# Modulated linear-attention block with gated channel mix over 16 samples

A Trainium2 kernel in raw Bass, and a series of changes to it. Each change is traced through the code, then its result is given.

The kernel pushes 16 samples of 256 by 128 through five pipeline stages, so that step `t` works on samples `t` to `t - 4` and prepares sample `t + 1`. Each engine calls its own `step` through `steps`, which unrolls the first and last steps in Python and runs the middle ones in a `Fori` loop of two steps per trip. The Tensor engine fills eight PSUM banks, the Scalar and Vector engines evacuate and normalise, the Pool engine does small elementwise work and the final add, and SP moves data by DMA. Semaphores that grow over the whole run order everything: `need` waits for a count computed from the sample number and caps it only when that count is a Python integer. Several buffers have two slots chosen by `off % 2`, the parity of the step.

## The inputs

The reference program's inputs, by name, type and shape:

~~~text
L0_attn_x: float32 [16, 256, 128]
L0_attn_Wq: float32 [128, 128]
L0_attn_bq: float32 [128]
L0_attn_Wk: float32 [128, 128]
L0_attn_bk: float32 [128]
L0_attn_Wv: float32 [128, 128]
L0_attn_bv: float32 [128]
L0_attn_Wo: float32 [128, 128]
L0_attn_bo: float32 [128]
L0_attn_W1: float32 [128, 512]
L0_attn_b1: float32 [512]
L0_attn_W2: float32 [512, 128]
L0_attn_b2: float32 [128]
L0_attn_g1: float32 [128]
L0_attn_beta1: float32 [128]
L0_attn_g2: float32 [128]
L0_attn_beta2: float32 [128]
L0_ffn_W_r: float32 [128, 128]
L0_ffn_W_k: float32 [128, 128]
L0_ffn_W_v: float32 [128, 128]
L0_ffn_mu_r: float32 [128]
L0_ffn_mu_k: float32 [128]
L0_c: float32 [16, 128]
L0_wmod: float32 [128, 768]
~~~

## The kernel

This version passes the check below.

~~~python
from contextlib import ExitStack
import numpy as np
import concourse.bass as bass
from concourse import mybir
F32 = mybir.dt.float32
BF16 = mybir.dt.bfloat16
ALU = mybir.AluOpType
ACT = mybir.ActivationFunctionType
S, L, D = 16, 256, 128
NC = L // 128
H, DH = 16, 8
FF = 4
EPS_ATTN = 1e-6
EPS_LN = 1e-5
STEPS_DEEP = 4
CA, CB, SA, SB = range(4)
BV_ROW, G_ROW, GB_ROW, GATE_ROW = range(4)
ROWS = ("bq", "g1", "beta1", "b1", "mu_r", "mu_k")
def build(nc, a, out, scratch):
    with ExitStack() as ctx:
        def sb(name, shape, dt=F32):
            return ctx.enter_context(nc.sbuf_tensor(name, shape, dt))
        def sem(name):
            return ctx.enter_context(nc.semaphore(name))
        banks = [ctx.enter_context(nc.psum_tensor(f"bank{i}", [128, 512], F32)) for i in range(8)]
        wq, wk, wv, wo = (sb(n, [128, D]) for n in ("wq", "wk", "wv", "wo"))
        w1 = sb("w1", [128, FF * 128])
        w2 = sb("w2", [128, FF, D])
        wmod = sb("wmod", [128, 6 * D])
        mix_w = sb("mix_w", [128, 3, D])
        mix_wT = sb("mix_wT", [128, 3 * D])
        ident = sb("ident", [128, 128])
        ones = sb("ones", [128, 1])
        headmask = sb("headmask", [128, H, DH])
        power = sb("power", [128, NC])
        eps = sb("eps", [128, NC])
        ones3 = sb("ones3", [3, L], BF16)
        neg1 = sb("neg1", [128, 1])
        c_in = sb("c_in", [S, D])
        tanh_c = sb("tanh_c", [128, S])
        silu2 = sb("silu2", [128, S])
        siluT = sb("siluT", [128, S])
        modT = sb("modT", [128, 4 * S])
        vec_rows = sb("vec_rows", [8, 128])
        vec_cols = sb("vec_cols", [128, 8])
        row_in = sb("row_in", [S, 3, D])
        gate_sign = sb("gate_sign", [S, 2, D])
        gate_pos = sb("gate_pos", [S, 2, D])
        gate_size = sb("gate_size", [S, 2, D])
        gates = sb("gates", [S, 2, D])
        mod_rows = sb("mod_rows", [S, 4, D])
        bias3 = sb("bias3", [3, 4, D])
        part_hi = sb("part_hi", [3, 4, D], BF16)
        part_mid = sb("part_mid", [3, 4, D], BF16)
        part_lo = sb("part_lo", [3, 4, D], BF16)
        rest1 = sb("rest1", [3, 4, D])
        rest2 = sb("rest2", [3, 4, D])
        pick1 = sb("pick1", [3, 4, D])
        pick2 = sb("pick2", [3, 4, D])
        bias_parts = sb("bias_parts", [3, 4, D], BF16)
        x_all = sb("x_all", [128, S * NC, D])
        bv_row = [sb(f"bv_row{p}", [128, D]) for p in range(2)]
        gm_rows = [sb(f"gm_rows{p}", [128, 3, D]) for p in range(2)]
        n1 = [sb(f"n1_{p}", [128, NC, D]) for p in range(2)]
        hT = [sb(f"hT{p}", [128, L]) for p in range(2)]
        exp_k = sb("exp_k", [128, NC, D])
        k_sb = sb("k_sb", [128, NC, D])
        exp_q = sb("exp_q", [128, L])
        qT = sb("qT", [128, L])
        a_sb = sb("a_sb", [128, D + 1])
        wv_mod = sb("wv_mod", [128, D])
        ksum = a_sb[:, D:D + 1]
        kv_raw = sb("kv_raw", [128, D])
        kvs = sb("kvs", [128, D + H])
        den = sb("den", [128, NC, H])
        rden = sb("rden", [128, NC, H])
        att = sb("att", [128, NC, D])
        attT = sb("attT", [128, L])
        ny = sb("ny", [128, NC, D])
        x1T = sb("x1T", [128, L])
        hid = sb("hid", [128, FF, L])
        z1 = sb("z1", [128, NC, D])
        xb = sb("xb", [128, NC, D])
        x2 = [sb(f"x2_{p}", [128, NC, D]) for p in range(2)]
        n3 = sb("n3", [128, NC, D])
        h2T = sb("h2T", [128, 1 + L])
        diff = sb("diff", [128, L])
        xrT = sb("xrT", [128, L])
        xkT = sb("xkT", [128, L])
        tanh_r = sb("tanh_r", [128, NC, D])
        relu_k = sb("relu_k", [128, L])
        ksqT = sb("ksqT", [128, L])
        wv_gate = sb("wv_gate", [128, D])
        prod = sb("prod", [128, NC, D])
        out_sb = sb("out_sb", [128, NC, D])
        NORMS = ("n1", "ny", "z", "n3")
        stats = {n: sb(f"stats_{n}", [128, NC, 6]) for n in NORMS}
        mv = {n: sb(f"mv_{n}", [128, NC, 2]) for n in NORMS}
        vare = {n: sb(f"vare_{n}", [128, NC]) for n in NORMS}
        rstd = {n: sb(f"rstd_{n}", [128, NC]) for n in NORMS}
        x_in = [sem(f"x_in{i}") for i in range(4)]
        c_loaded, wmod_loaded, vec_loaded, kq_loaded = map(sem, ("c_loaded", "wmod_loaded", "vec_loaded", "kq_loaded"))
        wvo_loaded, w1_loaded, w2_loaded, mix_loaded = map(sem, ("wvo_loaded", "w1_loaded", "w2_loaded", "mix_loaded"))
        row_loaded, bias_loaded, rows_stored = map(sem, ("row_loaded", "bias_loaded", "rows_stored"))
        bv_in = [sem(f"bv_in{p}") for p in range(2)]
        gm_in = [sem(f"gm_in{p}") for p in range(2)]
        stored = sem("stored")
        const_pool, const_dve = sem("const_pool"), sem("const_dve")
        pe_setup, act_setup, dve_setup = sem("pe_setup"), sem("act_setup"), sem("dve_setup")
        parts = sem("parts")
        (hT_mm, u_mm, x1T_mm, v_mm, k_mm, q_mm, attT_mm, w1a_mm, w1b_mm, h2T_mm, y_mm, aks_mm, z_mm, r_mm,
         kk_mm, kv_mm) = map(sem, ("hT_mm u_mm x1T_mm v_mm k_mm q_mm attT_mm w1a_mm w1b_mm h2T_mm y_mm aks_mm "
                                   "z_mm r_mm kk_mm kv_mm").split())
        (hT_ok, x1T_ok, expk_ok, expq_ok, attT_ok, hida_ok, hidb_ok, h2T_ok, a_ok, tanh_ok, reluk_ok) = map(
            sem, "hT_ok x1T_ok expk_ok expq_ok attT_ok hida_ok hidb_ok h2T_ok a_ok tanh_ok reluk_ok".split())
        (n1_ok, ny_ok, n3_ok, k_ok, q_ok, wvm_ok, kvr_ok, den_ok, rden_ok, att_ok, z1_ok, x2_ok, mix_ok,
         prod_ok) = map(sem, ("n1_ok ny_ok n3_ok k_ok q_ok wvm_ok kvr_ok den_ok rden_ok att_ok z1_ok x2_ok mix_ok "
                              "prod_ok").split())
        stats_ok = {n: sem(f"stats_ok_{n}") for n in NORMS}
        mv_ok = {n: sem(f"mv_ok_{n}") for n in NORMS}
        s16_ok, kv_ok, xb_ok, diff_ok, ksq_ok, wvg_ok, out_ok = map(
            sem, "s16_ok kv_ok xb_ok diff_ok ksq_ok wvg_ok out_ok".split())
        vare_ok = {n: sem(f"vare_ok_{n}") for n in NORMS}
        rstd_ok = {n: sem(f"rstd_ok_{n}") for n in NORMS}
        x_dram = a["x"].rearrange("s (c p) d -> p (s c) d", p=128)
        out_dram = out.rearrange("s (c p) d -> s p c d", p=128)
        def chunked(bank):
            return bank[:, 0:NC * D].rearrange("p (c d) -> p c d", c=NC)
        def steps(eng, step):
            for t in range(STEPS_DEEP + 1):
                step(0, t)
            with eng.Fori(STEPS_DEEP // 2, S // 2 - 1) as j:
                for off in (1, 2):
                    step(j, off)
            for t in range(S - 1, S + STEPS_DEEP):
                step(0, t)
        def live(j, off):
            return not isinstance(j, int) or 0 <= off < S
        def need(eng, signal, count, most=S):
            if isinstance(count, int):
                count = min(count, most)
                if count <= 0:
                    return
            eng.wait_ge(signal, count)
        block = ctx.enter_context(nc.Block())
        @block.sync
        def _(sp):
            sp.dma_start(x_all[:, 0:NC, :], x_dram[:, 0:NC, :]).then_inc(x_in[0], 16)
            sp.dma_start(wmod[:, :], a["wmod"]).then_inc(wmod_loaded, 16)
            sp.dma_start(wk[:, :], a["Wk"]).then_inc(kq_loaded, 16)
            sp.dma_start(wq[:, :], a["Wq"]).then_inc(kq_loaded, 16)
            sp.dma_start(x_all[:, NC:2 * NC, :], x_dram[:, NC:2 * NC, :]).then_inc(x_in[1], 16)
            sp.dma_start(wv[:, :], a["Wv"]).then_inc(wvo_loaded, 16)
            sp.dma_start(wo[:, :], a["Wo"]).then_inc(wvo_loaded, 16)
            sp.dma_start(x_all[:, 2 * NC:4 * NC, :], x_dram[:, 2 * NC:4 * NC, :]).then_inc(x_in[2], 16)
            sp.dma_start(w1[:, :], a["W1"]).then_inc(w1_loaded, 16)
            sp.dma_start(w2[:, :, :], a["W2"].rearrange("(f p) d -> p f d", p=128)).then_inc(w2_loaded, 16)
            for i, name in enumerate(("W_r", "W_k", "W_v")):
                sp.dma_start(mix_w[:, i, :], a[name]).then_inc(mix_loaded, 16)
            sp.dma_start(x_all[:, 4 * NC:, :], x_dram[:, 4 * NC:, :]).then_inc(x_in[3], 16)
            sp.wait_ge(dve_setup, 8)
            sp.dma_start(scratch, mod_rows[:, :, :]).then_inc(rows_stored, 16)
            sp.wait_ge(rows_stored, 16)
            def load_bv(j, off):
                if not live(j, off):
                    return
                s, p = 2 * j + off, off % 2
                need(sp, kvr_ok, s - 1)
                sp.dma_start(bv_row[p][:, :], scratch[bass.ds(s, 1), BV_ROW, :].broadcast_to([128, D])).then_inc(bv_in[p], 16)
            def load_gm(j, off):
                if not live(j, off):
                    return
                s, p = 2 * j + off, off % 2
                need(sp, wvg_ok, s - 1)
                sp.dma_start(gm_rows[p][:, :, :],
                             scratch[bass.ds(s, 1), G_ROW:, :].broadcast_to([128, 3, D])).then_inc(gm_in[p], 16)
            def store(j, off):
                if not live(j, off):
                    return
                s = 2 * j + off
                need(sp, out_ok, s + 1)
                sp.dma_start(out_dram[bass.ds(s, 1), :, :, :].squeeze(0), out_sb[:, :, :]).then_inc(stored, 16)
            load_bv(0, 0)
            def step(j, off):
                load_bv(j, off + 1)
                store(j, off - 4)
                load_gm(j, off - 1)
            steps(sp, step)
            sp.wait_ge(stored, 16 * S)
        @block.scalar
        def _(act):
            act.dma_start(c_in[:, :], a["c"]).then_inc(c_loaded, 16)
            for i, name in enumerate(("g1", "beta1", "mu_r", "mu_k")):
                act.dma_start(vec_rows[i:i + 1, :], a[name].rearrange("(a d) -> a d", a=1)).then_inc(vec_loaded, 16)
            act.dma_start(vec_rows[4:8, :], a["b1"].rearrange("(a d) -> a d", d=128)).then_inc(vec_loaded, 16)
            for i, name in enumerate(("bk", "bq", "bo", "b2")):
                act.dma_start(bias3[:, i, :], a[name].rearrange("(a d) -> a d", a=1).broadcast_to([3, D])).then_inc(bias_loaded, 16)
            for i, name in enumerate(("g2", "beta2", "bv")):
                act.dma_start(row_in[:, i, :], a[name].rearrange("(a d) -> a d", a=1).broadcast_to([S, D])).then_inc(row_loaded, 16)
            act.wait_ge(pe_setup, 1)
            nc.scalar.activation(tanh_c[:, :], banks[0][:, 0:S], ACT.Tanh, scale=0.5).then_inc(act_setup, 1)
            act.wait_ge(pe_setup, 2)
            nc.scalar.activation(vec_cols[:, :], banks[5][:, 0:8], ACT.Copy).then_inc(act_setup, 1)
            act.wait_ge(pe_setup, 6)
            nc.scalar.activation(mix_wT[:, :], banks[7][:, 0:3 * D], ACT.Copy).then_inc(act_setup, 1)
            act.wait_ge(act_setup, 2)
            def col(i):
                return vec_cols[:, i:i + 1]
            g1_col, beta1_col = col(0), col(1)
            act.wait_ge(dve_setup, 3)
            def step(j, off):
                t = 2 * j + off
                sa, sb_, sd, sc = t, t - 1, t - 2, t - 3
                if live(j, off):
                    need(act, y_mm, sa - 1)
                    need(act, hT_mm, sa + 1)
                    nc.scalar.activation(hT[off % 2][:, :], banks[0][:, 0:L], ACT.Identity,
                                         scale=modT[:, bass.ds(CA * S + t, 1)],
                                         bias=modT[:, bass.ds(SA * S + t, 1)]).then_inc(hT_ok, 1)
                if live(j, off - 2):
                    need(act, x1T_mm, sd + 1)
                    nc.scalar.activation(x1T[:, :], banks[2][:, 0:L], ACT.Identity, scale=g1_col,
                                         bias=beta1_col).then_inc(x1T_ok, 1)
                if live(j, off):
                    need(act, k_mm, sa + 1)
                    nc.scalar.activation(exp_k[:, :, :], chunked(banks[4]), ACT.Exp, bias=neg1[:, :]).then_inc(expk_ok, 1)
                    need(act, q_mm, sa + 1)
                    nc.scalar.activation(exp_q[:, :], banks[5][:, 0:L], ACT.Exp, bias=neg1[:, :]).then_inc(expq_ok, 1)
                if live(j, off - 1):
                    need(act, attT_mm, sb_ + 1)
                    nc.scalar.activation(attT[:, :], banks[0][:, 0:L], ACT.Copy).then_inc(attT_ok, 1)
                if live(j, off - 2):
                    need(act, w1a_mm, sd + 1)
                    for f in range(FF):
                        if f == 2:
                            need(act, w1b_mm, sd + 1)
                        last = nc.scalar.activation(hid[:, f, :], banks[7 if f < 2 else 6][:, (f % 2) * L:(f % 2 + 1) * L],
                                                    ACT.Relu, bias=col(4 + f))
                        if f % 2:
                            last.then_inc(hidb_ok if f == 3 else hida_ok, 1)
                if live(j, off - 3):
                    need(act, h2T_mm, sc + 1)
                    nc.scalar.activation(h2T[:, 1:1 + L], banks[2][:, 0:L], ACT.Identity,
                                         scale=modT[:, bass.ds(CB * S + sc, 1)],
                                         bias=modT[:, bass.ds(SB * S + sc, 1)]).then_inc(h2T_ok, 1)
                if live(j, off):
                    need(act, aks_mm, sa + 1)
                    nc.scalar.activation(a_sb[:, :], banks[3][:, 0:D + 1], ACT.Copy).then_inc(a_ok, 1)
                if live(j, off - 3):
                    need(act, r_mm, sc + 1)
                    nc.scalar.activation(tanh_r[:, :, :], chunked(banks[5]), ACT.Tanh, scale=0.5).then_inc(tanh_ok, 1)
                    need(act, kk_mm, sc + 1)
                    nc.scalar.activation(relu_k[:, :], banks[7][:, 0:L], ACT.Relu).then_inc(reluk_ok, 1)
            steps(act, step)
        @block.gpsimd
        def _(pool):
            nc.gpsimd.memset(ident[:, :], 0.0).then_inc(const_pool, 1)
            nc.gpsimd.memset(headmask[:, :, :], 1.0).then_inc(const_pool, 1)
            pool.wait_ge(const_pool, 2)
            nc.gpsimd.affine_select(out=ident[:, :], in_=ident[:, :], compare_op=ALU.not_equal, fill=1.0, base=0,
                                    pattern=[[-1, 128]], channel_multiplier=1).then_inc(const_pool, 1)
            nc.gpsimd.affine_select(out=headmask[:, :, :], in_=headmask[:, :, :], compare_op=ALU.is_ge, fill=0.0,
                                    base=0, pattern=[[-DH, H], [0, DH]], channel_multiplier=1).then_inc(const_pool, 1)
            pool.wait_ge(const_pool, 4)
            nc.gpsimd.affine_select(out=headmask[:, :, :], in_=headmask[:, :, :], compare_op=ALU.is_ge, fill=0.0,
                                    base=DH - 1, pattern=[[DH, H], [0, DH]], channel_multiplier=-1).then_inc(const_pool, 1)
            pool.wait_ge(const_pool, 5)
            pool.wait_ge(const_dve, 6)
            def norm_scale(name, count):
                need(pool, mv_ok[name], count)
                nc.gpsimd.tensor_tensor(vare[name][:, :], mv[name][:, :, 1], eps[:, :], ALU.add).then_inc(vare_ok[name], 1)
                need(pool, vare_ok[name], count)
                nc.gpsimd.tensor_tensor(rstd[name][:, :], vare[name][:, :], power[:, :], ALU.pow).then_inc(rstd_ok[name], 1)
            norm_scale("n1", 1)
            def step(j, off):
                t = 2 * j + off
                sa, sb_, sd, sc, se = t, t - 1, t - 2, t - 3, t - 4
                if live(j, off - 4):
                    need(pool, stored, 16 * se, 16 * S)
                    need(pool, prod_ok, se + 1)
                    nc.gpsimd.tensor_tensor(out_sb[:, :, :], x2[off % 2][:, :, :], prod[:, :, :],
                                            ALU.add).then_inc(out_ok, 1)
                if live(j, off - 3):
                    norm_scale("n3", sc + 1)
                if live(j, off + 1):
                    norm_scale("n1", sa + 2)
                if live(j, off - 3):
                    need(pool, h2T_ok, sc + 1)
                    nc.gpsimd.tensor_tensor(diff[:, :], h2T[:, 1:1 + L], h2T[:, 0:L], ALU.subtract).then_inc(diff_ok, 1)
                if live(j, off - 1):
                    norm_scale("ny", sb_ + 1)
                if live(j, off):
                    need(pool, a_ok, sa + 1)
                    nc.gpsimd.tensor_tensor(kvs[:, D:D + H], headmask[:, :, 0], ksum[:, 0:1].broadcast_to([128, H]),
                                            ALU.mult).then_inc(s16_ok, 1)
                if live(j, off - 2):
                    need(pool, x2_ok, sd)
                    need(pool, gm_in[off % 2], 16 * (j + (off - 2) // 2 + 1), 16 * S)
                    nc.gpsimd.tensor_tensor(xb[:, :, :], x_all[:, bass.ds(NC * sd, NC), :],
                                            gm_rows[off % 2][:, GB_ROW - 1:GB_ROW, :].broadcast_to([128, NC, D]),
                                            ALU.add).then_inc(xb_ok, 1)
                if live(j, off):
                    need(pool, kvr_ok, sa + 1)
                    nc.gpsimd.tensor_tensor(kvs[:, 0:D], kv_raw[:, :], headmask[:, :, :].rearrange("p h d -> p (h d)"),
                                            ALU.mult).then_inc(kv_ok, 1)
                if live(j, off - 2):
                    norm_scale("z", sd + 1)
                if live(j, off - 3):
                    need(pool, reluk_ok, sc + 1)
                    nc.gpsimd.tensor_tensor(ksqT[:, :], relu_k[:, :], relu_k[:, :], ALU.mult).then_inc(ksq_ok, 1)
                    nc.gpsimd.tensor_tensor(wv_gate[:, :], mix_wT[:, 2 * D:3 * D], gm_rows[(off - 3) % 2][:, GATE_ROW - 1, :],
                                            ALU.mult).then_inc(wvg_ok, 1)
            pool.wait_ge(act_setup, 3)
            steps(pool, step)
        @block.vector
        def _(dve):
            nc.vector.memset(ones[:, :], 1.0).then_inc(const_dve, 1)
            nc.vector.memset(neg1[:, :], -1.0).then_inc(const_dve, 1)
            nc.vector.memset(ones3[:, :], 1.0).then_inc(const_dve, 1)
            nc.vector.memset(h2T[:, 0:1], 0.0).then_inc(const_dve, 1)
            nc.vector.memset(eps[:, :], EPS_LN).then_inc(const_dve, 1)
            nc.vector.memset(power[:, :], -0.5).then_inc(const_dve, 1)
            def norm_stats(name, source):
                for c in range(NC):
                    last = nc.vector.bn_stats(stats[name][:, c, :], source(c))
                last.then_inc(stats_ok[name], 1)
            def norm_mv(name):
                for c in range(NC):
                    last = nc.vector.bn_aggr(mv[name][:, c, :], stats[name][:, c, :])
                last.then_inc(mv_ok[name], 1)
            def normalise(name, dest, source, count, signal):
                need(dve, rstd_ok[name], count)
                for c in range(NC):
                    last = nc.vector.tensor_scalar(dest[:, c, :], source(c), mv[name][:, c, 0:1], rstd[name][:, c:c + 1],
                                                   ALU.subtract, ALU.mult)
                last.then_inc(signal, 1)
            def x_chunk(j, off):
                return lambda c: x_all[:, bass.ds(NC * (2 * j + off) + c, 1), :].squeeze(1)
            dve.wait_ge(x_in[0], 16)
            norm_stats("n1", x_chunk(0, 0))
            dve.wait_ge(stats_ok["n1"], 1)
            norm_mv("n1")
            dve.wait_ge(act_setup, 1)
            nc.vector.scalar_tensor_tensor(silu2[:, :], tanh_c[:, :], 1.0, banks[0][:, 0:S], ALU.add, ALU.mult).then_inc(dve_setup, 1)
            normalise("n1", n1[0], x_chunk(0, 0), 1, n1_ok)
            dve.wait_ge(dve_setup, 1)
            nc.vector.tensor_scalar(siluT[:, :], silu2[:, :], 0.5, None, ALU.mult).then_inc(dve_setup, 1)
            dve.wait_ge(bias_loaded, 64)
            dve.wait_ge(const_pool, 5)
            nc.vector.tensor_scalar(bias3[:, 0:2, :], bias3[:, 0:2, :], 1.0, None, ALU.add).then_inc(parts, 1)
            dve.wait_ge(parts, 1)
            nc.vector.tensor_copy(part_hi[:, :, :], bias3[:, :, :]).then_inc(parts, 1)
            dve.wait_ge(parts, 2)
            nc.vector.tensor_tensor(rest1[:, :, :], bias3[:, :, :], part_hi[:, :, :], ALU.subtract).then_inc(parts, 1)
            dve.wait_ge(parts, 3)
            nc.vector.tensor_copy(part_mid[:, :, :], rest1[:, :, :]).then_inc(parts, 1)
            dve.wait_ge(parts, 4)
            nc.vector.tensor_tensor(rest2[:, :, :], rest1[:, :, :], part_mid[:, :, :], ALU.subtract).then_inc(parts, 1)
            dve.wait_ge(parts, 5)
            nc.vector.tensor_copy(part_lo[:, :, :], rest2[:, :, :]).then_inc(parts, 1)
            nc.vector.tensor_scalar(pick1[:, :, :], part_hi[:, :, :], ident[0:3, 0:1], None, ALU.mult).then_inc(parts, 1)
            dve.wait_ge(parts, 7)
            nc.vector.scalar_tensor_tensor(pick2[:, :, :], part_mid[:, :, :], ident[0:3, 1:2], pick1[:, :, :], ALU.mult,
                                           ALU.add).then_inc(parts, 1)
            dve.wait_ge(parts, 8)
            nc.vector.scalar_tensor_tensor(bias_parts[:, :, :], part_lo[:, :, :], ident[0:3, 2:3], pick2[:, :, :], ALU.mult,
                                           ALU.add).then_inc(parts, 1)
            dve.wait_ge(pe_setup, 3)
            nc.vector.tensor_scalar(modT[:, 0:2 * S], banks[1][:, 0:2 * S], 1.0, None, ALU.add)
            nc.vector.tensor_copy(modT[:, 2 * S:4 * S], banks[1][:, 2 * S:4 * S]).then_inc(dve_setup, 1)
            def gate_rows():
                dve.wait_ge(pe_setup, 4)
                dve.wait_ge(row_loaded, 48)
                raw = banks[2][0:S, 0:2 * D].rearrange("p (k d) -> p k d", k=2)
                nc.vector.tensor_scalar(gate_sign[:, :, :], raw, 0.0, 2.0, ALU.is_ge, ALU.mult)
                nc.vector.tensor_scalar(gate_pos[:, :, :], raw, 0.25, None, ALU.max).then_inc(dve_setup, 1)
                dve.wait_ge(dve_setup, 4)
                nc.vector.scalar_tensor_tensor(gate_size[:, :, :], raw, -1.0, gate_pos[:, :, :], ALU.mult,
                                               ALU.max).then_inc(dve_setup, 1)
                dve.wait_ge(dve_setup, 5)
                nc.vector.scalar_tensor_tensor(gates[:, :, :], gate_sign[:, :, :], -1.0, gate_size[:, :, :], ALU.add,
                                               ALU.mult).then_inc(dve_setup, 1)
                dve.wait_ge(dve_setup, 6)
                nc.vector.tensor_tensor(mod_rows[:, G_ROW, :], gates[:, 0, :], row_in[:, 0, :], ALU.mult)
                nc.vector.tensor_tensor(mod_rows[:, GB_ROW, :], gates[:, 0, :], row_in[:, 1, :], ALU.mult)
                nc.vector.tensor_scalar(mod_rows[:, GATE_ROW, :], gates[:, 1, :], 0.5, None, ALU.mult).then_inc(dve_setup, 1)
                dve.wait_ge(pe_setup, 5)
                nc.vector.tensor_tensor(mod_rows[:, BV_ROW, :], banks[3][0:S, 0:D], row_in[:, 2, :], ALU.add).then_inc(dve_setup, 1)
            gate_rows()
            def step(j, off):
                t = 2 * j + off
                sa, sb_, sd, sc, se = t, t - 1, t - 2, t - 3, t - 4
                u = banks[1][:, 0:NC * (D + H)].rearrange("p (c e) -> p c e", c=NC)
                y = chunked(banks[1])
                z = chunked(banks[6])
                if live(j, off - 3):
                    need(dve, rstd_ok["z"], sc + 1)
                    for c in range(NC):
                        last = nc.vector.scalar_tensor_tensor(z1[:, c, :], z[:, c, :], mv["z"][:, c, 0:1],
                                                              gm_rows[(off - 3) % 2][:, G_ROW - 1, :], ALU.subtract, ALU.mult)
                    last.then_inc(z1_ok, 1)
                if live(j, off - 1):
                    need(dve, u_mm, sb_ + 1)
                    nc.vector.tensor_scalar(den[:, :, :], u[:, :, D:D + H], EPS_ATTN, None, ALU.add).then_inc(den_ok, 1)
                if live(j, off - 3):
                    need(dve, z1_ok, sc + 1)
                    need(dve, xb_ok, sc + 1)
                    need(dve, out_ok, sc - 1)
                    for c in range(NC):
                        last = nc.vector.scalar_tensor_tensor(x2[(off - 3) % 2][:, c, :], z1[:, c, :], rstd["z"][:, c:c + 1],
                                                              xb[:, c, :], ALU.mult, ALU.add)
                    last.then_inc(x2_ok, 1)
                if live(j, off - 1):
                    need(dve, den_ok, sb_ + 1)
                    nc.vector.reciprocal(rden[:, :, :], den[:, :, :]).then_inc(rden_ok, 1)
                    need(dve, rden_ok, sb_ + 1)
                    for c in range(NC):
                        last = nc.vector.tensor_tensor(att[:, c, :].rearrange("p (h d) -> p h d", h=H),
                                                       u[:, c, 0:D].rearrange("p (h d) -> p h d", h=H),
                                                       rden[:, c, :].unsqueeze(2).broadcast_to([128, H, DH]), ALU.mult)
                    last.then_inc(att_ok, 1)
                if live(j, off - 3):
                    need(dve, x2_ok, sc + 1)
                    norm_stats("n3", lambda c: x2[(off - 3) % 2][:, c, :])
                    need(dve, stats_ok["n3"], sc + 1)
                if live(j, off - 4):
                    need(dve, v_mm, se + 1)
                    need(dve, out_ok, se)
                    nc.vector.scalar_tensor_tensor(prod[:, :, :], tanh_r[:, :, :], 1.0, chunked(banks[3]), ALU.add,
                                                   ALU.mult).then_inc(prod_ok, 1)
                if live(j, off - 3):
                    norm_mv("n3")
                if live(j, off + 1):
                    if isinstance(j, int) and off < 4:
                        dve.wait_ge(x_in[(1, 2, 2, 3)[off]], 16)
                    norm_stats("n1", x_chunk(j, off + 1))
                    need(dve, stats_ok["n1"], sa + 2)
                if live(j, off):
                    need(dve, expk_ok, sa + 1)
                    nc.vector.scalar_tensor_tensor(k_sb[:, :, :], exp_k[:, :, :], 1.0, chunked(banks[4]), ALU.min,
                                                   ALU.max).then_inc(k_ok, 1)
                if live(j, off + 1):
                    norm_mv("n1")
                if live(j, off - 3):
                    need(dve, h2T_mm, sc)
                    normalise("n3", n3, lambda c: x2[(off - 3) % 2][:, c, :], sc + 1, n3_ok)
                if live(j, off):
                    need(dve, expq_ok, sa + 1)
                    nc.vector.scalar_tensor_tensor(qT[:, :], exp_q[:, :], 1.0, banks[5][:, 0:L], ALU.min,
                                                   ALU.max).then_inc(q_ok, 1)
                    need(dve, kv_mm, sa)
                    nc.vector.tensor_scalar(wv_mod[:, :], wv[:, :], modT[:, bass.ds(CA * S + t, 1)], None,
                                            ALU.mult).then_inc(wvm_ok, 1)
                if live(j, off - 1):
                    need(dve, y_mm, sb_ + 1)
                    norm_stats("ny", lambda c: y[:, c, :])
                    need(dve, stats_ok["ny"], sb_ + 1)
                if live(j, off + 1):
                    need(dve, aks_mm, sa)
                    normalise("n1", n1[(off + 1) % 2], x_chunk(j, off + 1), sa + 2, n1_ok)
                if live(j, off - 1):
                    norm_mv("ny")
                if live(j, off - 1):
                    normalise("ny", ny, lambda c: y[:, c, :], sb_ + 1, ny_ok)
                if live(j, off - 3):
                    need(dve, diff_ok, sc + 1)
                    nc.vector.scalar_tensor_tensor(xrT[:, :], diff[:, :], vec_cols[:, 2:3], h2T[:, 0:L], ALU.mult, ALU.add)
                    nc.vector.scalar_tensor_tensor(xkT[:, :], diff[:, :], vec_cols[:, 3:4], h2T[:, 0:L], ALU.mult,
                                                   ALU.add).then_inc(mix_ok, 1)
                if live(j, off - 2):
                    need(dve, z_mm, sd + 1)
                    norm_stats("z", lambda c: z[:, c, :])
                    need(dve, stats_ok["z"], sd + 1)
                if live(j, off):
                    need(dve, kv_mm, sa + 1)
                    need(dve, a_ok, sa + 1)
                    need(dve, bv_in[off % 2], 16 * (j + off // 2 + 1), 16 * S)
                    nc.vector.scalar_tensor_tensor(kv_raw[:, :], bv_row[off % 2][:, :], ksum[:, 0:1], banks[3][:, 0:D],
                                                   ALU.mult, ALU.add).then_inc(kvr_ok, 1)
                if live(j, off - 2):
                    norm_mv("z")
            dve.wait_ge(act_setup, 2)
            dve.wait_ge(wvo_loaded, 32)
            steps(dve, step)
        @block.tensor
        def _(pe):
            pe.wait_ge(const_pool, 5)
            pe.wait_ge(c_loaded, 16)
            nc.tensor.transpose(banks[0][:, 0:S], c_in[:, :], ident[0:S, 0:S]).then_inc(pe_setup, 1)
            pe.wait_ge(vec_loaded, 80)
            nc.tensor.transpose(banks[5][:, 0:8], vec_rows[:, :], ident[0:8, 0:8]).then_inc(pe_setup, 1)
            pe.wait_ge(dve_setup, 2)
            pe.wait_ge(wmod_loaded, 16)
            for i, chunk in enumerate((1, 4, 0, 3)):
                last = nc.tensor.matmul(banks[1][:, i * S:(i + 1) * S], wmod[:, chunk * D:(chunk + 1) * D], siluT[:, :],
                                        start=True, stop=True)
            last.then_inc(pe_setup, 1)
            for i, chunk in enumerate((2, 5)):
                last = nc.tensor.matmul(banks[2][0:S, i * D:(i + 1) * D], siluT[:, :], wmod[:, chunk * D:(chunk + 1) * D],
                                        start=True, stop=True)
            last.then_inc(pe_setup, 1)
            pe.wait_ge(dve_setup, 3)
            pe.wait_ge(wvo_loaded, 32)
            nc.tensor.matmul(banks[3][0:S, 0:D], modT[:, SA * S:(SA + 1) * S], wv[:, :], start=True, stop=True).then_inc(pe_setup, 1)
            pe.wait_ge(mix_loaded, 48)
            for i in range(3):
                last = nc.tensor.transpose(banks[7][:, i * D:(i + 1) * D], mix_w[:, i, :], ident[:, :])
            last.then_inc(pe_setup, 1)
            pe.wait_ge(kq_loaded, 32)
            pe.wait_ge(w1_loaded, 16)
            pe.wait_ge(w2_loaded, 16)
            pe.wait_ge(parts, 9)
            pe.wait_ge(act_setup, 3)
            wrT, wkT = mix_wT[:, 0:D], mix_wT[:, D:2 * D]
            def transpose_in(bank, tile, signal):
                for c in range(NC):
                    last = nc.tensor.transpose(bank[:, c * 128:(c + 1) * 128], tile[:, c, :], ident[:, :])
                last.then_inc(signal, 1)
            def bias_into(bank, i):
                nc.tensor.matmul(chunked(bank), ones3[:, 0:128], bias_parts[:, i:i + 1, :].broadcast_to([3, NC, D]),
                                 start=True, stop=False)
            def residual_into(bank, tileT, c):
                return nc.tensor.matmul(bank[:, c * D:(c + 1) * D], tileT[:, c * 128:(c + 1) * 128], ident[:, :],
                                        start=False, stop=False, is_transpose=RES_TRANSPOSE)
            def feed_forward_out(f0, f1):
                for f in range(f0, f1):
                    for c in range(NC):
                        last = nc.tensor.matmul(banks[6][:, c * D:(c + 1) * D], hid[:, f, c * 128:(c + 1) * 128], w2[:, f, :],
                                                start=False, stop=(f == FF - 1 and c == NC - 1))
                return last
            def step(j, off):
                t = 2 * j + off
                sa, sb_, sd, sc, se = t, t - 1, t - 2, t - 3, t - 4
                if live(j, off):
                    need(pe, n1_ok, sa + 1)
                    need(pe, attT_ok, sa - 1)
                    transpose_in(banks[0], n1[off % 2], hT_mm)
                if live(j, off - 1):
                    need(pe, q_ok, sb_ + 1)
                    need(pe, s16_ok, sb_ + 1)
                    need(pe, kv_ok, sb_ + 1)
                    need(pe, ny_ok, sb_)
                    for c in range(NC):
                        last = nc.tensor.matmul(banks[1][:, c * (D + H):(c + 1) * (D + H)], qT[:, c * 128:(c + 1) * 128],
                                                kvs[:, :], start=True, stop=True)
                    last.then_inc(u_mm, 1)
                if live(j, off - 2):
                    need(pe, ny_ok, sd + 1)
                    need(pe, h2T_ok, sd - 1)
                    transpose_in(banks[2], ny, x1T_mm)
                if live(j, off - 4):
                    need(pe, ksq_ok, se + 1)
                    need(pe, wvg_ok, se + 1)
                    need(pe, kvr_ok, se + 4)
                    for c in range(NC):
                        last = nc.tensor.matmul(banks[3][:, c * D:(c + 1) * D], ksqT[:, c * 128:(c + 1) * 128], wv_gate[:, :],
                                                start=True, stop=True)
                    last.then_inc(v_mm, 1)
                if live(j, off):
                    need(pe, hT_ok, sa + 1)
                    need(pe, k_ok, sa)
                    bias_into(banks[4], 0)
                    for c in range(NC):
                        last = nc.tensor.matmul(banks[4][:, c * D:(c + 1) * D], hT[off % 2][:, c * 128:(c + 1) * 128],
                                                wk[:, :], start=False, stop=(c == NC - 1))
                    last.then_inc(k_mm, 1)
                    need(pe, q_ok, sa)
                    need(pe, tanh_ok, sa - 3)
                    nc.tensor.matmul(banks[5][:, 0:L], bias_parts[:, 1, :], ones3[:, :], start=True, stop=False)
                    nc.tensor.matmul(banks[5][:, 0:L], wq[:, :], hT[off % 2][:, :], start=False, stop=True).then_inc(q_mm, 1)
                if live(j, off - 1):
                    need(pe, att_ok, sb_ + 1)
                    need(pe, hT_ok, sb_ + 2)
                    transpose_in(banks[0], att, attT_mm)
                if live(j, off - 2):
                    need(pe, x1T_ok, sd + 1)
                    need(pe, hida_ok, sd)
                    need(pe, reluk_ok, sd - 1)
                    for f in range(2):
                        last = nc.tensor.matmul(banks[7][:, f * L:(f + 1) * L], w1[:, f * 128:(f + 1) * 128], x1T[:, :],
                                                start=True, stop=True)
                    last.then_inc(w1a_mm, 1)
                    need(pe, z1_ok, sd)
                    for f in range(2):
                        last = nc.tensor.matmul(banks[6][:, f * L:(f + 1) * L], w1[:, (2 + f) * 128:(3 + f) * 128],
                                                x1T[:, :], start=True, stop=True)
                    last.then_inc(w1b_mm, 1)
                if live(j, off - 3):
                    need(pe, n3_ok, sc + 1)
                    need(pe, x1T_ok, sc + 2)
                    transpose_in(banks[2], n3, h2T_mm)
                if live(j, off - 1):
                    need(pe, attT_ok, sb_ + 1)
                    bias_into(banks[1], 2)
                    for c in range(NC):
                        residual_into(banks[1], hT[(off - 1) % 2], c)
                        last = nc.tensor.matmul(banks[1][:, c * D:(c + 1) * D], attT[:, c * 128:(c + 1) * 128], wo[:, :],
                                                start=False, stop=(c == NC - 1))
                    last.then_inc(y_mm, 1)
                if live(j, off):
                    need(pe, k_ok, sa + 1)
                    if live(j, off - 4):
                        need(pe, prod_ok, se + 1)
                    else:
                        need(pe, kvr_ok, sa)
                    for c in range(NC):
                        nc.tensor.matmul(banks[3][:, 0:D], n1[off % 2][:, c, :], k_sb[:, c, :], start=(c == 0),
                                         stop=(c == NC - 1))
                    for c in range(NC):
                        last = nc.tensor.matmul(banks[3][:, D:D + 1], k_sb[:, c, :], ones[:, :], start=(c == 0),
                                                stop=(c == NC - 1))
                    last.then_inc(aks_mm, 1)
                if live(j, off - 2):
                    need(pe, hidb_ok, sd + 1)
                    bias_into(banks[6], 3)
                    for c in range(NC):
                        residual_into(banks[6], x1T, c)
                    feed_forward_out(0, 2)
                if live(j, off):
                    need(pe, a_ok, sa + 1)
                    need(pe, wvm_ok, sa + 1)
                    nc.tensor.matmul(banks[3][:, 0:D], a_sb[:, 0:D], wv_mod[:, :], start=True, stop=True).then_inc(kv_mm, 1)
                if live(j, off - 2):
                    feed_forward_out(2, FF).then_inc(z_mm, 1)
                if live(j, off - 3):
                    need(pe, mix_ok, sc + 1)
                    need(pe, q_ok, sc + 4)
                    for c in range(NC):
                        last = nc.tensor.matmul(banks[5][:, c * D:(c + 1) * D], xrT[:, c * 128:(c + 1) * 128], wrT,
                                                start=True, stop=True)
                    last.then_inc(r_mm, 1)
                    need(pe, hida_ok, sc + 2)
                    nc.tensor.matmul(banks[7][:, 0:L], wkT, xkT[:, :], start=True, stop=True).then_inc(kk_mm, 1)
            steps(pe, step)
RES_TRANSPOSE = True
_NAMES = ("x", "Wq", "bq", "Wk", "bk", "Wv", "bv", "Wo", "bo", "W1", "b1", "W2", "b2", "g1", "beta1", "g2", "beta2")
_INS = {f"L0_attn_{n}": n for n in _NAMES}
_INS |= {f"L0_ffn_{n}": n for n in ("W_r", "W_k", "W_v", "mu_r", "mu_k")}
_INS |= {"L0_c": "c", "L0_wmod": "wmod"}
def kernel(**inputs):
    import concourse.bacc as bacc
    from concourse.bass_utils import run_bass_kernel_spmd
    nc = bacc.Bacc("TRN2", target_bir_lowering=False, num_devices=1)
    arrays, aps = {}, {}
    for name, short in _INS.items():
        arr = np.ascontiguousarray(inputs[name])
        arrays[f"in_{name}"] = arr
        aps[short] = nc.dram_tensor(f"in_{name}", arr.shape, mybir.dt.from_np(arr.dtype), kind="ExternalInput").ap()
    out = nc.dram_tensor("out", (S, L, D), F32, kind="ExternalOutput").ap()
    scratch = nc.dram_tensor("mod_rows_dram", (S, 4, D), F32, kind="Internal").ap()
    build(nc, aps, out, scratch)
    r = run_bass_kernel_spmd(nc, [arrays], core_ids=[0])
    return r.results[0]["out"]
~~~

## The check

Each version is built for the chip and then run in the instruction-level simulator with its race detector on. The run must end, and the outputs must be finite and agree with the reference within bounds. A version can fail by a data race (a PSUM bank conflict among them), a semaphore race, a deadlock, NaN or inf, wrong values, a read of memory that it has not written, or a refusal by the build. The simulator fills memory that was never written with NaN and refuses most reads of bytes that still belong to an earlier tile.

## Change 1, to the kernel above

~~~diff
--- before.py
+++ after.py
@@ -92,7 +92,7 @@
         ksqT = sb("ksqT", [128, L])
         wv_gate = sb("wv_gate", [128, D])
         prod = sb("prod", [128, NC, D])
-        out_sb = sb("out_sb", [128, NC, D])
+        out_sb = [sb(f"out_sb{p}", [128, NC, D]) for p in range(2)]
         NORMS = ("n1", "ny", "z", "n3")
         stats = {n: sb(f"stats_{n}", [128, NC, 6]) for n in NORMS}
         mv = {n: sb(f"mv_{n}", [128, NC, 2]) for n in NORMS}
@@ -104,7 +104,7 @@
         row_loaded, bias_loaded, rows_stored = map(sem, ("row_loaded", "bias_loaded", "rows_stored"))
         bv_in = [sem(f"bv_in{p}") for p in range(2)]
         gm_in = [sem(f"gm_in{p}") for p in range(2)]
-        stored = sem("stored")
+        stored = [sem(f"stored{p}") for p in range(2)]
         const_pool, const_dve = sem("const_pool"), sem("const_dve")
         pe_setup, act_setup, dve_setup = sem("pe_setup"), sem("act_setup"), sem("dve_setup")
         parts = sem("parts")
@@ -127,12 +127,12 @@
         def chunked(bank):
             return bank[:, 0:NC * D].rearrange("p (c d) -> p c d", c=NC)
         def steps(eng, step):
-            for t in range(STEPS_DEEP + 1):
+            for t in range(STEPS_DEEP):
                 step(0, t)
             with eng.Fori(STEPS_DEEP // 2, S // 2 - 1) as j:
-                for off in (1, 2):
+                for off in range(2):
                     step(j, off)
-            for t in range(S - 1, S + STEPS_DEEP):
+            for t in range(S - 2, S + STEPS_DEEP):
                 step(0, t)
         def live(j, off):
             return not isinstance(j, int) or 0 <= off < S
@@ -177,16 +177,17 @@
             def store(j, off):
                 if not live(j, off):
                     return
-                s = 2 * j + off
+                s, p = 2 * j + off, off % 2
                 need(sp, out_ok, s + 1)
-                sp.dma_start(out_dram[bass.ds(s, 1), :, :, :].squeeze(0), out_sb[:, :, :]).then_inc(stored, 16)
+                sp.dma_start(out_dram[bass.ds(s, 1), :, :, :].squeeze(0), out_sb[p][:, :, :]).then_inc(stored[p], 16)
             load_bv(0, 0)
             def step(j, off):
                 load_bv(j, off + 1)
                 store(j, off - 4)
                 load_gm(j, off - 1)
             steps(sp, step)
-            sp.wait_ge(stored, 16 * S)
+            for p in range(2):
+                sp.wait_ge(stored[p], 16 * (S // 2))
         @block.scalar
         def _(act):
             act.dma_start(c_in[:, :], a["c"]).then_inc(c_loaded, 16)
@@ -276,9 +277,9 @@
                 t = 2 * j + off
                 sa, sb_, sd, sc, se = t, t - 1, t - 2, t - 3, t - 4
                 if live(j, off - 4):
-                    need(pool, stored, 16 * se, 16 * S)
+                    need(pool, stored[off % 2], 16 * (j + (off - 4) // 2), 16 * S)
                     need(pool, prod_ok, se + 1)
-                    nc.gpsimd.tensor_tensor(out_sb[:, :, :], x2[off % 2][:, :, :], prod[:, :, :],
+                    nc.gpsimd.tensor_tensor(out_sb[off % 2][:, :, :], x2[off % 2][:, :, :], prod[:, :, :],
                                             ALU.add).then_inc(out_ok, 1)
                 if live(j, off - 3):
                     norm_scale("n3", sc + 1)
~~~

The change splits `out_sb` and `stored` into two parity slots each and moves the bounds in `steps` so that the `Fori` body covers offsets 0 and 1 instead of 1 and 2. Two things are to be checked: whether the `stored[off % 2]` count in the pool step covers the last store from that `out_sb` slot, and whether `steps` still runs every step exactly once, with the right parity.

At step `t` the Pool add writes sample `se`, which is `t - 4`, into `out_sb[off % 2]`. SP reads it in `store` under `need(sp, out_ok, s + 1)` and adds 16 to `stored[p]`. The slot has had `se // 2` earlier stores. In the loop, `se` is 2j-4 or 2j-3, and `16 * (j + (off - 4) // 2)` is 16(j-2) for both. Unrolled, `off` 19 gives 112, seven stores, under the cap of 256. Each store follows an add that waited for every earlier store of its slot, so one DMA at a time raises each semaphore. The Trainium skill's page "DMA: Bandwidth & Descriptors" lets a full count stand for finished data in that case. The wait covers the last store.

`steps` unrolls 0 to 3, loops j = 2 to 6 over 4 to 13, and unrolls 14 to 19: 4 + 10 + 6 = 20 steps, once each. `t` is `2 * j + off`, so `off % 2` is its parity. At both loop offsets the waits on `bv_in` and `gm_in` ask 16(j+1) and 16j, the slot's loads up to that sample. The `x_in` waits under `off < 4` all sit in unrolled steps. Each final wait asks 128, eight stores.

Verdict: it passes the check.

Result: the version passed the check.

## Change 2, on top of change 1

~~~diff
--- before.py
+++ after.py
@@ -277,7 +277,7 @@
                 t = 2 * j + off
                 sa, sb_, sd, sc, se = t, t - 1, t - 2, t - 3, t - 4
                 if live(j, off - 4):
-                    need(pool, stored[off % 2], 16 * (j + (off - 4) // 2), 16 * S)
+                    need(pool, stored[off % 2], 16 * (j + (off - 4) // 2))
                     need(pool, prod_ok, se + 1)
                     nc.gpsimd.tensor_tensor(out_sb[off % 2][:, :, :], x2[off % 2][:, :, :], prod[:, :, :],
                                             ALU.add).then_inc(out_ok, 1)
~~~

The change drops the fourth argument, `16 * S`, from the pool step's `need` on `stored[off % 2]`, so the default `most=S` applies. Two things are to be checked: whether the count left after the `min` in `need` still covers the last store from that `out_sb` slot in the unrolled steps, and whether the `Fori` steps, where `j` is no integer, wait for the same stores as before.

In unrolled steps 14 to 19, `j` is the integer 0, so `need` applies `min(count, most)`. The counts `16 * (j + (off - 4) // 2)` run from 80 to 112, while `most` is 16, so each of these waits asks only 16. At `off` 19 the Pool writes sample 15 into `out_sb[1]`. The slot's last reader is the store of sample 13, the seventh there, which completes at `stored[1]` = 112. The wait for 16 was met by the store of sample 1. The block's other wait, `need(pool, prod_ok, se + 1)`, counts Vector products, and those wait on `out_ok`, which each Pool add raises before its own store begins. The DMA's full completion count would show that its read is over.

In the `Fori` steps `count` is no integer, so the `min` is skipped and the wait stays 16(j-2), up to 64, matching the slot's earlier stores.

The loop is safe, but sample 15's sum can overwrite `out_sb[1]` while sample 13's DMA is still reading it: a data race.

Verdict: it fails with a data race.

Result: the version failed with a data race.

~~~text
RaceCondition: Single-core race (core 0)
WRITE(out_sb1) without proper synchronization with prior op READ(out_sb1) that updates stored1 to 112, but this WRITE only waited on stored1 >= 96. The prior op is SDMA packets on HWDGE queue of SP (qSPDynamicHW) engines 0,1,2,3,4,5,6,7,8,9,10,11,12,13,14,15 (#59 on engine 0).
Prior Instruction I-157 :  SP DMACopy wait:S[out_ok]>=14 out=[dt.float32@out_set+425984:[[128, 128], [16384, 2], [1, 128]]] in=[dt.float32@out_sb1_set:[[256, 128], [128, 2], [1, 128]]] queue=qSPDynamicHW mode=Copy oob_is_err=True cce_op=AluOpType.bypass single_packet=False ant_dge_precooked=True  update:S[stored1]+=16
[cut]
~~~

## Change 3, to the kernel above

~~~diff
--- before.py
+++ after.py
@@ -127,12 +127,12 @@
         def chunked(bank):
             return bank[:, 0:NC * D].rearrange("p (c d) -> p c d", c=NC)
         def steps(eng, step):
-            for t in range(STEPS_DEEP + 1):
+            for t in range(STEPS_DEEP):
                 step(0, t)
             with eng.Fori(STEPS_DEEP // 2, S // 2 - 1) as j:
-                for off in (1, 2):
+                for off in range(2):
                     step(j, off)
-            for t in range(S - 1, S + STEPS_DEEP):
+            for t in range(S - 2, S + STEPS_DEEP):
                 step(0, t)
         def live(j, off):
             return not isinstance(j, int) or 0 <= off < S
~~~

The change moves the bounds in `steps` so that the `Fori` body covers offsets 0 and 1 instead of 1 and 2, keeping the single `out_sb` and `stored`. Two things are to be checked: whether the waits computed from `j`, such as `16 * se` on `stored`, hold the right counts from the first loop step on, and whether every step runs exactly once with matching parity buffers.

The first loop step has j = 2, `off` 0, `t` 4 and `se` 0. `16 * se` is then 0 at run time, a wait that `stored` meets while `out_sb` is still unused. `need(dve, out_ok, sc - 1)` and `need(dve, out_ok, se)` also ask 0. `need(pe, kvr_ok, se + 4)` asks 4, which steps 0 to 3 supply. From there, `out_sb` has had `se` stores of 16 each before sample `se`, and each store follows an add that waited for all earlier ones, so the count names finished DMAs. Loop counts skip the `min`; the largest per-sample one, `sa + 2` at step 13, is 15, within the 16 available. At both loop offsets the floor divisions on `bv_in` and `gm_in` give 16(j+1) and 16j, the slot's loads up to that sample. The counts hold.

`steps` covers 0 to 3, then 4 to 13 with j = 2 to 6, then 14 to 19, each once. `2 * j` is even, so `off` carries the parity. The Vector engine writes sample `t - 3` to `x2[(off - 3) % 2]`, and one step later the Pool reads it as sample `t - 4` from `x2[off % 2]`, the same slot. `gm_rows` is likewise indexed by the sample's parity at its load and all three reads.

Verdict: it passes the check.

Result: the version passed the check.
